# A change to a kernel

A Trainium2 kernel in raw Bass. Each change is traced through the code before it is run; then its result is given, and at the end why.

## The inputs

From the reference program:

~~~python
kernel_name = 'mk_macaron_d1_jaxref_r8_19df3a'
~~~

The reference program's inputs, by name, type and shape:

~~~text
L0_attn_x: float32 [2, 1024, 256]
L0_attn_Wq: float32 [256, 256]
L0_attn_Wk: float32 [256, 256]
L0_attn_Wv: float32 [256, 256]
L0_attn_Wo: float32 [256, 256]
L0_attn_Wg1: float32 [256, 16]
L0_attn_Wg2: float32 [16, 256]
L0_attn_norm_weight: float32 [256]
L0_ffn_gate_weight: float32 [32, 256]
L0_ffn_w1: float32 [32, 128, 256]
L0_ffn_w2: float32 [32, 256, 128]
L0_ffn_w3: float32 [32, 128, 256]
L0_ffn_sw1: float32 [256, 256]
L0_ffn_sw2: float32 [256, 256]
L0_ffn_sw3: float32 [256, 256]
~~~

## The kernel

This version passes the check below. Parts that the changes do not touch are left out, as marked.

~~~python
import numpy as np
import concourse.bass as bass
from concourse import mybir
from contextlib import ExitStack
F32 = mybir.dt.float32
F16 = mybir.dt.float16
I32 = mybir.dt.int32
ALU = mybir.AluOpType
ACT = mybir.ActivationFunctionType
AX = mybir.AxisListType
P = 128
B, N, H = 2, 1024, 256
T = B * N
NT = T // P
KC = H // P
E, I = 32, 128
NG, TOPG, TOPK = 8, 3, 6
EG = E // NG
SI = 256
HEADS, HD = 16, 16
HC = P // HD
CH = N // P
ST = (T * TOPG + NG * (P - 1)) // P
ST += ST % 2
ROW = H + E
LN_EPS, RMS_EPS = 1e-5, 1e-6
WG = KC * 2 * EG * I
SHIFT = E * H // WG
X_SCALE = 2.0 ** 11
R = 4
TB, KS = 512, SI // P
QKV = 3 * H + HEADS
def constant_layout():
    parts = [("ident", P), ("before", P), ("iota", P), ("token", NT), ("rank0", NT), ("block", P),
             ("head", HC), ("decay_k", HEADS), ("decay_c", KC), ("decay_q", KC * P), ("cos", CH * HD), ("sin", CH * HD), ("decay", HEADS * P)]
    at, where = 0, {}
    for name, width in parts:
        where[name] = (at, width)
        at += width
    return where, at
CONST, CONST_W = constant_layout()
def wait(eng, sem, value):
    if not (isinstance(value, int) and value <= 0):
        eng.wait_ge(sem, value)
def last_of(value, most):
    return min(value, most) if isinstance(value, int) else value
def hold(eng, sem, value, held):
    wait(eng, sem, value)
    eng.sem_inc(held, 1)
class Chain:
    def __init__(self, eng, sem):
        self.eng, self.sem, self.n, self.k = eng, sem, 0, 0
    def __call__(self, ins):
        self.n, self.k = self.n + 1, self.k + 1
        ins.then_inc(self.sem, 1)
        self.eng.wait_ge(self.sem, self.n)
    def loop(self, turns, steps, body, start=0):
        before = self.n
        with self.eng.Fori(start, start + turns) as it:
            self.n, self.k = it * steps + (before - start * steps), 0
            body(it)
            assert self.k == steps, (self.k, steps)
        self.n = before + turns * steps
def program(nc, x_in, w13_in, w2_in, gate_in, sw13_in, sw2_in, wqkv_in, wg2_in, wo_in, nw_in,
            const_in, out, table, y_table):
    ctx = ExitStack()
    with ctx:
        def sb(name, shape, dt=F32):
            return ctx.enter_context(nc.sbuf_tensor(name, shape, dt))
        def sem(name):
            return ctx.enter_context(nc.semaphore(name))
        bank = [ctx.enter_context(nc.psum_tensor(f"bank{i}", [P, 512], F32)) for i in range(8)]
# ... lines 73 to 76 left out
        def half13(g, part):
            return g * 2 * WG + part * WG
        def raw13(g):
            return weights[:, (g + SHIFT) * WG:(g + SHIFT + 1) * WG]
# ... lines 81 to 83 left out
        def piece(width):
            nonlocal at
            at += width
            return small[:, at - width:at]
# ... lines 88 to 90 left out
        half, eps_ln, eps_rms = sb("half", [P, HEADS]), sb("eps_ln", [P, 1]), sb("eps_rms", [P, HEADS])
        def c(name, a=0, b=None):
            o, w = CONST[name]
            return const[:, o + a:o + (w if b is None else b)]
        ident = c("ident")
        s_c, s_small, s_big = sem("s_c"), sem("s_small"), sem("s_big")
        s_held = sem("s_held")
        ch, chp = Chain(nc.vector, sem("s_ch")), Chain(nc.gpsimd, sem("s_chp"))
        s_x = [sem(f"s_x{q}") for q in range(4)]
        s_raw = [sem(f"s_raw{q}") for q in range(NG // 2)]
        N_SMALL = 7
# ... lines 102 to 124 left out
        def inverse_root(chp, out, value, width, eps, ready):
            chp(nc.gpsimd.tensor_tensor(out[:, 0:width], value, eps, ALU.add))
            nc.gpsimd.tensor_tensor(out[:, 0:width], out[:, 0:width], half[:, 0:width], ALU.pow).then_inc(ready, 1)
        def normalise(out, i, mv, rs):
            return nc.vector.tensor_scalar(out, x[:, bass.ds(i * H, H)], mv[:, 0:1], rs[:, 0:1],
                                           ALU.subtract, ALU.mult)
        def ffn(f, then):
            with ExitStack() as mem:
                def sb(name, shape, dt=F32):
                    return mem.enter_context(nc.sbuf_tensor(f"{name}_{f}", shape, dt))
                def sem(name):
                    return ctx.enter_context(nc.semaphore(f"{name}_{f}"))
                slots = sb("slots", [P, ST], I32)
                combine = sb("combine", [P, NT * TOPG], I32)
                group = sb("group", [P, ST], I32)
                route(f, sem, slots, combine, group)
                experts(f, sem, slots, group)
                then(combine)
        def route(f, sem, slots, combine, group):
            with ExitStack() as mem:
                def sb(name, shape, dt=F32):
                    return mem.enter_context(nc.sbuf_tensor(f"{name}_{f}", shape, dt))
# ... lines 147 to 157 left out
                exponent, w_scale = sb("exponent", [P, 1], I32), sb("w_scale", [P, 1], I32)
                s_d, s_e, s_wt, s_wst = sem("s_d"), sem("s_e"), sem("s_wt"), sem("s_wst")
                s_gm, s_pos, s_oh, s_idx = sem("s_gm"), sem("s_pos"), sem("s_oh"), sem("s_idx")
                s_ones, s_h, s_hc, s_g, s_y, s_yc, s_xa = (
                    sem(n) for n in ("s_ones", "s_h", "s_hc", "s_g", "s_y", "s_yc", "s_xa"))
                E16, G16, W3 = NT * E, NT * NG, NT * TOPG
                sc, msk, t1, t2, wts, ones = (sb(n, [P, E16]) for n in ("sc", "msk", "t1", "t2", "wts", "ones"))
                top, red, red2 = sb("top", [P, NT * 8]), sb("red", [P, NT]), sb("red2", [P, NT])
# ... lines 166 to 178 left out
                bTs, bYs = (bank[0], bank[2]), (bank[0], bank[1])
                def v3(ap, k):
                    return ap.rearrange("p (t k) -> p t k", k=k)
                def wide(ap, k):
                    return ap.unsqueeze(2).broadcast_to([P, ap.shape[1], k])
                with nc.Block() as block:
                    @block.sync
                    def _(sp):
                        if f == 0:
                            load_all(sp)
                        for u in range(R):
                            sp.sem_inc(s_st[u], 16)
                        with sp.Fori(0, NT // R) as it:
                            for u in range(R):
                                wait(sp, s_xn, it * R + u + 1)
                                sp.dma_start(table[bass.ds((it * R + u) * P, P), 0:H], xn[u][:, :]
                                             ).then_inc(s_st[u], 16)
                        if f == 0:
                            load_w13(sp)
                            load_w2(sp, s_lo)
                        wait(sp, s_wt, 1)
                        sp.dma_start(table.rearrange("(t p) r -> p t r", p=P)[:, :, H:ROW], v3(wts[:, :], E)
                                     ).then_inc(s_wst, 16)
                        for u in range(R):
                            wait(sp, s_st[u], NT // R * 16 + 16)
                        wait(sp, s_wst, 16)
                    @block.gpsimd
                    def _(pool):
                        if f == 0:
                            nc.gpsimd.memset(half[:, :], -0.5)
                            nc.gpsimd.memset(eps_ln[:, :], LN_EPS)
                            chp(nc.gpsimd.memset(eps_rms[:, :], RMS_EPS))
                        def rstd(i, u):
                            wait(pool, s_var, i + 1)
                            inverse_root(chp, rs[u], mv[u][:, 1:2], 1, eps_ln[:, :], s_rstd)
                        rstd(0, 0)
                        rstd(1, 1)
                        def body(it):
                            for u in range(R):
                                rstd(it * R + u + 2, (u + 2) % R)
                        chp.loop(NT // R - 1, R, body)
                        rstd(NT - 2, R - 2)
                        rstd(NT - 1, R - 1)
                        for it in range(T // TB + 1):
                            if it < T // TB:
                                wait(pool, s_hc, it + 1)
                                wait(pool, s_y, it * 4 - 4)
                                nc.gpsimd.tensor_tensor(gTs[it % 2][:, :], s1[:, :], s3[:, :], ALU.mult).then_inc(s_g, 1)
                            for i in range(max(it * 4 - 4, 0), it * 4):
                                wait(pool, s_yc, i + 1)
                                nc.gpsimd.tensor_tensor(x[:, i * H:(i + 1) * H], x[:, i * H:(i + 1) * H],
                                                        ys[i % 2][:, :], ALU.add).then_inc(s_xa, 1)
                    @block.scalar
                    def _(act):
                        act.sem_inc(s_xt, 2)
                        with act.Fori(0, NT // R) as it:
                            for u in range(R):
                                i = it * R + u
                                wait(act, s_tr, i + 1 + R)
                                wait(act, s_lg, i + 1)
                                nc.scalar.copy(xt[u][:, :], bTs[u % 2][:, 0:H]).then_inc(s_xt1, 1)
                                nc.scalar.copy(xnT[:, :].rearrange("p (c t) -> p c t", c=KC)[:, :, bass.ds(i * P, P)],
                                               bTs[u % 2][:, 0:H].rearrange("p (c t) -> p c t", c=KC)).then_inc(s_xt, 1)
                        wait(act, s_d, 1)
                        nc.scalar.activation(sc[:, :], t1[:, :], ACT.Exp).then_inc(s_e, 1)
                        def evacuate(it):
                            wait(act, s_h, it + 1)
                            wait(act, s_g, it)
                            for k in range(KS):
                                nc.scalar.activation(s1[:, k * TB:(k + 1) * TB], bH[k][:, :], ACT.Silu)
                            for k in range(KS):
                                last = nc.scalar.copy(s3[:, k * TB:(k + 1) * TB], bH[KS + k][:, :])
                            last.then_inc(s_hc, 1)
                        def output(it, u):
                            i = it * 4 + u
                            wait(act, s_y, i + 1)
                            wait(act, s_xa, i - 1)
                            nc.scalar.mul(ys[u % 2][:, :], bYs[u % 2][:, 0:H], 0.5).then_inc(s_yc, 1)
                        def square(g):
                            wait(act, s_raw[g // 2], 32)
                            nc.scalar.activation(w13[:, g * WG:(g + 1) * WG], raw13(g), ACT.Square,
                                                 accum_out=squares[:, g:g + 1]).then_inc(s_sq, 1)
                        def high(g):
                            wait(act, s_scale, 1)
                            wait(act, s_lo, g - SHIFT + 1)
                            nc.scalar.activation(w13[:, half13(g, 0):half13(g, 0) + WG], raw13(g), ACT.Copy,
                                                 scale=w_scale[:, :].bitcast(F32)).then_inc(s_hi, 1)
                        for it in range(T // TB):
                            evacuate(it)
                            for u in range(4):
                                if it:
                                    output(it - 1, u)
                                if f == 0:
                                    (square if it < 2 else high)(it % 2 * 4 + u)
                        for u in range(4):
                            output(T // TB - 1, u)
                    @block.vector
                    def _(dve):
# ... lines 277 to 287 left out
                        if f == 0:
                            for q in range(1, NT // R):
                                wait(dve, s_x[q], 16)
                        def body(it):
                            for u in range(R):
                                statistics(dve, ch, it * R + u + 2, st[(u + 2) % R], mv[(u + 2) % R], s_var)
                                norm(it * R + u, u, it)
# ... lines 295 to 300 left out
                        nc.vector.tensor_copy(before16[:, :], c("before"))
                        nc.vector.tensor_copy(iota16[:, :], c("iota"))
                        nc.vector.memset(ones16[:, :], 1.0)
                        nc.vector.memset(ones[:, :], 1.0).then_inc(s_ones, 1)
                        wait(dve, s_ones, 1)
                        wait(dve, s_lg, NT + R)
                        lg = v3(bL[:, 0:E16], E)
                        ch(nc.vector.tensor_reduce(red[:, :], lg, AX.X, ALU.max))
# ... lines 309 to 314 left out
                        def scales():
# ... lines 316 to 319 left out
                            nc.vector.tensor_scalar(w_scale[:, :], exponent[:, :], -2.0 ** 23, 204 * 2.0 ** 23,
                                                    ALU.mult, ALU.add).then_inc(s_scale, 1)
                            ch(nc.vector.tensor_scalar(h_scale[:, :], exponent[:, :], 2.0 ** 23, 39 * 2.0 ** 23,
                                                       ALU.mult, ALU.add))
# ... lines 324 to 352 left out
                        ch(nc.vector.tensor_scalar(inti[:, 0:NG], inti[:, 0:NG], 7, None, ALU.arith_shift_right))
                        ch(nc.vector.tensor_copy(start[:, :], inti[:, 0:NG]))
                        ch(nc.vector.tensor_tensor_scan(end[:, :], ones[:, 0:NG], start[:, :], 0.0, ALU.mult, ALU.add))
                        ch(nc.vector.tensor_tensor(start[:, :], end[:, :], start[:, :], ALU.subtract))
                        ch(nc.vector.tensor_scalar(start[:, :], start[:, :], float(P), None, ALU.mult))
                        ch(nc.vector.tensor_tensor(v3(slot[:, :], NG), v3(bPos[:, 0:G16], NG),
                                                   start[:, :].unsqueeze(1).broadcast_to([P, NT, NG]), ALU.add))
# ... lines 360 to 419 left out
                    def _(pe):
# ... lines 421 to 447 left out
                        def shared_in(it, m):
                            if it == 0 and m == 0:
                                wait(pe, s_xt, NT + 2)
                                wait(pe, s_small, N_SMALL * 16)
                            wait(pe, s_hc, it)
                            for k in range(KC):
                                last = nc.tensor.matmul(
# ... lines 455 to 457 left out
                            if m == 2 * KS - 1:
                                last.then_inc(s_h, 1)
                        def shared_out(it, u):
                            wait(pe, s_g, it + 1)
                            wait(pe, s_yc, it * 4 + u - 1)
                            for k in range(KS):
                                last = nc.tensor.matmul(bYs[u % 2][:, 0:H], gTs[it % 2][:, k * TB + u * P:k * TB + (u + 1) * P],
                                                        sw2[:, k * H:(k + 1) * H],
                                                        start=(k == 0), stop=(k == KS - 1))
                            last.then_inc(s_y, 1)
                        def ranks():
                            wait(pe, s_gm, 1)
# ... lines 470 to 492 left out
                        pieces += [(shared_out, T // TB - 1, u) for u in range(4)]
                        def some(n):
                            for piece, it, part in pieces[:n]:
                                piece(it, part)
                            del pieces[:n]
                        some(8)
                        ranks()
                        some(2)
                        for i in range(NT):
                            if f == 0 and i == NT // 2:
                                wait(pe, s_sq, NG)
                                nc.tensor.matmul(bPos[:, 0:NG], ones[:, 0:P], squares[:, :], start=True, stop=True
                                                 ).then_inc(s_sum, 1)
                            tokens_of_slots(i)
                            some(1 if f == 0 else i % 2)
                        some(len(pieces))
        def experts(f, sem, slots, group):
            with ExitStack() as mem:
                def sb(name, shape, dt=F32):
                    return mem.enter_context(nc.sbuf_tensor(f"{name}_{f}", shape, dt))
                rows = [sb(f"rows{u}", [P, ROW]) for u in range(R)]
                window = [sb(f"window{u}", [P, R], I32) for u in range(2)]
                xh, xl = ([sb(f"{n}{u}", [P, H], F16) for u in range(2)] for n in ("exh", "exl"))
                s1 = [sb(f"es{u}", [P, EG * I]) for u in range(2)]
                g = [sb(f"eg{u}", [P, EG * I]) for u in range(2)]
                gT = [sb(f"egT{u}", [P, EG * I]) for u in range(2)]
                y = [sb(f"ey{u}", [P, H]) for u in range(R)]
                s_win = sem("s_win")
                s_rows = [sem(f"s_rows{u}") for u in range(R)]
                s_free = sem("s_free")
                s_xp, s_xh, s_xt, s_h, s_s, s_g, s_gp, s_gt, s_yp, s_y = (
                    sem(n) for n in ("e_xp", "e_xh", "e_xt", "e_h", "e_s", "e_g", "e_gp", "e_gt", "e_yp", "e_y"))
# ... lines 525 to 527 left out
                with nc.Block() as block:
                    @block.gpsimd
                    def _(pool):
                        with pool.Fori(0, ST // (2 * R)) as it:
                            for w in range(2):
                                nc.gpsimd.tensor_copy(window[w][:, :], slots[:, bass.ds(it * 2 * R + w * R, R)]
                                                      ).then_inc(s_win, 1)
                                wait(pool, s_win, it * 2 + w + 1)
                                for u in range(R):
                                    hold(pool, s_free, it * 2 * R + w * R + u + 1, s_held)
                                    pool.indirect_dma_start(
                                        out=rows[u][:, :], out_offset=None, in_=table,
                                        in_offset=bass.IndirectOffsetOnAxis(ap=window[w][:, u:u + 1], axis=0)
                                    ).then_inc(s_rows[u], 16)
                    @block.tensor
                    def _(pe):
                        def weights(t):
                            return pe.value_load(group[0:1, bass.ds(t, 1)], min_val=0, max_val=NG - 1)
                        def transpose_in(t, u, q):
                            wait(pe, s_rows[u], (q + 1) * 16)
                            wait(pe, s_xt, t + 1)
                            for k in range(KC):
                                last = nc.tensor.transpose(bX[:, k * P:(k + 1) * P],
                                                           rows[u][:, k * P:(k + 1) * P], ident)
                            last.then_inc(s_xp, 1)
                        def up(t, u):
                            gr = weights(t)
                            wait(pe, s_xt, t + 2)
                            wait(pe, s_g, t + 1)
                            for m, b in enumerate((bH1[u % 2], bH3[u % 2])):
                                for k in range(KC):
                                    for x16, part in ((xh, 0), (xh, 1), (xl, 0)):
                                        last = nc.tensor.matmul(
                                            b[:, :], x16[u % 2][:, k * P:(k + 1) * P],
                                            w13[:, bass.ds(gr * (2 * WG) + (part * WG + (k * 2 + m) * EG * I), EG * I)],
                                            start=(k == 0 and x16 is xh and part == 0),
                                            stop=(k == KC - 1 and x16 is xl))
                            last.then_inc(s_h, 1)
                        def transpose_mid(t, u):
                            wait(pe, s_g, t + 3)
                            wait(pe, s_gt, t + 1)
                            for k in range(EG):
                                last = nc.tensor.transpose(bG[:, k * I:(k + 1) * I],
                                                           g[u % 2][:, k * I:(k + 1) * I], ident)
                            last.then_inc(s_gp, 1)
                        def down(t, u):
                            gr = weights(t)
                            wait(pe, s_gt, t + 2)
                            wait(pe, s_y, t + 1)
                            for k in range(EG):
                                last = nc.tensor.matmul(bY[:, 0:H], gT[u % 2][:, k * I:(k + 1) * I],
                                                        w2[:, bass.ds(gr * EG * H + k * H, H)],
                                                        start=(k == 0), stop=(k == EG - 1))
                            last.then_inc(s_yp, 1)
                        def step(t, u, q, mid=True, out=True, ahead=True):
                            if ahead:
                                transpose_in(t + 1, (u + 1) % R, q + (u == R - 1))
                            up(t, u)
                            if mid:
                                transpose_mid(t - 1, u - 1)
                            if out:
                                down(t - 2, u - 2)
                        transpose_in(0, 0, 0)
                        wait(pe, s_big, SHIFT * 16)
                        for t in range(R):
                            step(t, t, 0, t > 0, t > 1)
                        with pe.Fori(1, ST // R - 1) as it:
                            for u in range(R):
                                step(it * R + u, u, it)
                        for u in range(R):
                            step(ST - R + u, u, ST // R - 1, ahead=(u < R - 1))
                        transpose_mid(ST - 1, R - 1)
                        down(ST - 2, 0)
                        down(ST - 1, 1)
                    @block.scalar
                    def _(act):
                        act.sem_inc(s_y, 1)
                        def copy_in(t, u):
                            wait(act, s_xp, t + 1)
                            wait(act, s_h, t - 1)
                            nc.scalar.activation(xh[u % 2][:, :], bX[:, 0:H], ACT.Copy, scale=X_SCALE).then_inc(s_xh, 1)
                        def step(t, u, yq, out=True, tile=True, ahead=True):
                            if tile and ahead:
                                copy_in(t + 1, u + 1)
                            if tile:
                                wait(act, s_h, t + 1)
                                wait(act, s_g, t + 1)
                                nc.scalar.activation(s1[u % 2][:, :], bH1[u % 2][:, :], ACT.Silu,
                                                     scale=h_scale[:, :].bitcast(F32)).then_inc(s_s, 1)
                            if out:
                                wait(act, s_yp, t - 1)
                                wait(act, s_yst[(u - 2) % R], yq * 16 + 16)
                                nc.scalar.copy(y[(u - 2) % R][:, :], bY[:, 0:H]).then_inc(s_y, 1)
                        copy_in(0, 0)
                        for t in range(R):
                            step(t, t, 0, t > 1)
                        with act.Fori(1, ST // R - 1) as it:
                            for u in range(R):
                                step(it * R + u, u, it - (u < 2))
                        for u in range(R):
                            step(ST - R + u, u, ST // R - 1 - (u < 2), ahead=u < R - 1)
                        step(ST, 0, ST // R - 1, tile=False)
                        step(ST + 1, 1, ST // R - 1, tile=False)
                    @block.vector
                    def _(dve):
                        dve.sem_inc(s_g, 2)
                        dve.sem_inc(s_gt, 1)
                        dve.sem_inc(s_xt, 1)
                        dve.sem_inc(s_free, R)
                        def low_in(t, u):
                            wait(dve, s_xh, t + 1)
                            wait(dve, s_h, t - 1)
                            nc.vector.scalar_tensor_tensor(xl[u % 2][:, :], bX[:, 0:H], X_SCALE, xh[u % 2][:, :],
                                                           ALU.mult, ALU.subtract).then_inc(s_xt, 1)
                        def product(t, u):
                            gr = dve.value_load(group[0:1, bass.ds(t, 1)], min_val=0, max_val=NG - 1)
                            wait(dve, s_s, t + 1)
                            wait(dve, s_gp, t - 1)
                            for k in range(EG):
                                last = nc.vector.scalar_tensor_tensor(
                                    g[u % 2][:, k * I:(k + 1) * I], s1[u % 2][:, k * I:(k + 1) * I],
                                    rows[u][:, bass.ds(gr * EG + (H + k), 1)], bH3[u % 2][:, k * I:(k + 1) * I],
                                    ALU.mult, ALU.mult)
                            last.then_inc(s_g, 1)
                            wait(dve, s_g, t + 3)
                            dve.sem_inc(s_free, 1)
                        def copy_mid(t, u):
                            wait(dve, s_gp, t + 1)
                            wait(dve, s_yp, t - 1)
                            nc.vector.tensor_copy(gT[u % 2][:, :], bG[:, :]).then_inc(s_gt, 1)
                        def step(t, u, ahead=True, mid=True):
                            if ahead:
                                low_in(t + 1, u + 1)
                            product(t, u)
                            if mid:
                                copy_mid(t - 1, u - 1)
                        low_in(0, 0)
                        for t in range(R):
                            step(t, t, mid=t > 0)
                        with dve.Fori(1, ST // R - 1) as it:
                            for u in range(R):
                                step(it * R + u, u)
                        for u in range(R):
                            step(ST - R + u, u, ahead=u < R - 1)
                        copy_mid(ST - 1, 1)
                    @block.sync
                    def _(sp):
                        for u in range(R):
                            sp.sem_inc(s_yst[u], 16)
                        with sp.Fori(0, ST // R) as it:
                            for u in range(R):
                                wait(sp, s_y, it * R + u + 2)
                                sp.dma_start(y_table[bass.ds((it * R + u) * P, P), :], y[u][:, :]
                                             ).then_inc(s_yst[u], 16)
                        for u in range(R):
                            wait(sp, s_yst[u], ST // R * 16 + 16)
        def gather_back(combine):
            f = 1
            def sem(name):
                return ctx.enter_context(nc.semaphore(name))
            with ExitStack() as mem:
                rows = [mem.enter_context(nc.sbuf_tensor(f"back{u}_{f}", [P, H], F32)) for u in range(2 * TOPG)]
                window = [mem.enter_context(nc.sbuf_tensor(f"bwin{u}_{f}", [P, TOPG], I32)) for u in range(2)]
                s_win, s_add, s_out = sem("b_win"), sem("b_add"), sem("s_out")
                s_rows = [sem(f"b_rows{u}") for u in range(2)]
                with nc.Block() as block:
                    @block.gpsimd
                    def _(pool):
                        with pool.Fori(0, NT // 2) as it:
                            for u in range(2):
                                wait(pool, s_add, it * 2 + u + 1)
                                nc.gpsimd.tensor_copy(window[u][:, :], combine[:, bass.ds((it * 2 + u) * TOPG, TOPG)]
                                                      ).then_inc(s_win, 1)
                                hold(pool, s_win, it * 2 + u + 1, s_held)
                                for k in range(TOPG):
                                    pool.indirect_dma_start(
                                        out=rows[u * TOPG + k][:, :], out_offset=None, in_=y_table,
                                        in_offset=bass.IndirectOffsetOnAxis(ap=window[u][:, k:k + 1], axis=0)
                                    ).then_inc(s_rows[u], 16)
                    @block.vector
                    def _(dve):
                        dve.sem_inc(s_add, 2)
                        def body(it):
                            for u in range(2):
                                xs = x[:, bass.ds((it * 2 + u) * H, H)]
                                wait(dve, s_rows[u], (it + 1) * TOPG * 16)
                                for k in range(TOPG):
                                    ch(nc.vector.tensor_tensor(xs, xs, rows[u * TOPG + k][:, :], ALU.add))
                                dve.sem_inc(s_add, 1)
                        ch.loop(NT // 2, 2 * TOPG, body)
                    @block.sync
                    def _(sp):
                        with sp.Fori(0, NT) as i:
                            wait(sp, s_add, i + 3)
                            sp.dma_start(out[bass.ds(i * P, P), :], x[:, bass.ds(i * H, H)]).then_inc(s_out, 16)
                        wait(sp, s_out, NT * 16)
        def attention(combine):
            with ExitStack() as mem:
                def sb(name, shape, dt=F32):
                    return mem.enter_context(nc.sbuf_tensor(f"{name}_a", shape, dt))
                def pair(name, width, rows=P):
                    return [sb(f"{name}{b}", [rows, width]) for b in range(B)]
                def sem(name):
                    return ctx.enter_context(nc.semaphore(f"a_{name}"))
                st, mv, rstd, window = pair("st", 6), pair("mv", 2), pair("rstd", 1), [
                    mem.enter_context(nc.sbuf_tensor(f"awin{b}", [P, TOPG], I32)) for b in range(B)]
# ... lines 734 to 746 left out
                bXT, bQK, bV, bGate, bTT, bS, bO = bank[0], bank[1], bank[2], bank[3], bank[4], bank[5:7], bank[7]
                def heads(ap):
                    return ap.rearrange("p (h d) -> p h d", d=HD)
                HEADS_AT = (0, 2, 1, 3)
                def run(stages, loop):
                    def step(n, b):
                        for stage, ahead in stages:
                            m, c = n + (b + ahead) // B, (b + ahead) % B
                            if not isinstance(m, int) or 0 <= m < CH:
                                stage(m, c, m * B + c)
# ... lines 757 to 761 left out
                with nc.Block() as block:
                    @block.tensor
                    def _(pe):
                        def loop(first, end, body):
                            with pe.Fori(first, end) as n:
                                body(n)
# ... lines 768 to 857 left out
                    def _(act):
                        def loop(first, end, body):
                            with act.Fori(first, end) as n:
                                body(n)
# ... lines 862 to 902 left out
                    @block.gpsimd
                    def _(pool):
                        for s in (swap_ok, kd_ok, qd_ok):
                            pool.sem_inc(s, 2)
                        def gather_rows(n, b, j):
                            hold(pool, s_add, j + 1, s_held)
                            nc.gpsimd.tensor_copy(window[b][:, :], combine[:, bass.ds((n + b * CH) * TOPG, TOPG)]
                                                  ).then_inc(s_win, 1)
                            hold(pool, s_win, j + 1, s_held)
                            for k in range(TOPG):
                                pool.indirect_dma_start(
                                    out=back[k][b][:, :], out_offset=None, in_=y_table,
                                    in_offset=bass.IndirectOffsetOnAxis(ap=window[b][:, k:k + 1], axis=0)
                                ).then_inc(s_back[b], 16)
                        def rstd_x(n, b, j):
                            wait(pool, s_var, j + 1)
                            inverse_root(chp, rstd[b], mv[b][:, 1:2], 1, eps_ln[:, :], s_rstd)
                        def swapped(n, b, j):
                            wait(pool, qk_ok, j + 3)
                            hold(pool, rot_ok, j + 1, s_held)
                            for a in range(2):
                                o, i = a * HD // 2, (1 - a) * HD // 2
                                s = const[:, bass.ds(n * HD + (CONST["sin"][0] + o), HD // 2)]
                                last = nc.gpsimd.tensor_tensor(
                                    heads(swap[b][:, :])[:, :, o:o + HD // 2], heads(qk[b][:, :])[:, :, i:i + HD // 2],
                                    s.unsqueeze(1).broadcast_to([P, 2 * HEADS, HD // 2]), ALU.mult)
                            last.then_inc(swap_ok, 1)
                        def decayed_k(n, b, j):
                            wait(pool, rot_ok, j + 3)
                            wait(pool, o_ok, j + 1)
                            nc.gpsimd.tensor_tensor(heads(kd[b][:, :]), heads(rot[b][:, H:2 * H]),
                                                    c("decay_k").unsqueeze(2).broadcast_to([P, HEADS, HD]), ALU.mult
                                                    ).then_inc(kd_ok, 1)
                        def decayed_q(n, b, j):
                            wait(pool, qt_ok, j + 2)
                            wait(pool, o_ok, j + 1)
                            nc.gpsimd.tensor_tensor(qd[b][:, :], qT[b][:, :], c("decay_q"), ALU.mult).then_inc(qd_ok, 1)
                        def rms(n, b, j):
                            wait(pool, ms_ok, j + 1)
                            inverse_root(chp, rs[b], ms[b][:, :], HEADS, eps_rms[:, :], rs_ok)
                        run([(decayed_q, -1), (swapped, 0), (gather_rows, 3), (decayed_k, 0), (rstd_x, 2), (rms, -1)],
                            lambda first, end, body: chp.loop(end - first, 2 * B, body, first))
# ... lines 945 to 1011 left out
                        def add(n, b, j):
                            wait(dve, wo_ok, j + 3)
                            xs = x[:, bass.ds((n + b * CH) * H, H)]
                            nc.vector.tensor_tensor(xs, xs, bGate[:, 0:H], ALU.add).then_inc(xa_ok, 1)
# ... lines 1016 to 1021 left out
def constants():
# ... lines 1023 to 1032 left out
    values = {
        "ident": np.eye(P), "before": (p[:, None] < p[None, :]), "iota": np.tile(p, (P, 1)),
        "token": p[:, None] + P * np.arange(NT)[None, :],
        "rank0": np.tile(TOPG * np.arange(NT) + 1, (P, 1)),
# ... lines 1037 to 1048 left out
def kernel(**inputs):
# ... lines 1050 to 1052 left out
    def rows(m, chunks):
        return m.reshape(chunks, P, -1).transpose(1, 0, 2).reshape(P, -1)
# ... lines 1055 to 1070 left out
    args = [nc.dram_tensor("in_" + k, v.shape, F32, kind="ExternalInput").ap() for k, v in arrays.items()]
    args.append(nc.dram_tensor("out_x", (T, H), F32, kind="ExternalOutput").ap())
    args.append(nc.dram_tensor("token_table", (T, ROW), F32, kind="Internal").ap())
    args.append(nc.dram_tensor("slot_table", (ST * P, H), F32, kind="Internal").ap())
# ... lines 1075 to 1078 left out
~~~

## The check

Each version is built for the chip and then run in the instruction-level simulator with its race detector on. The run must end, and the outputs must be finite and agree with the reference within bounds. A version can fail by a data race, a semaphore race, a deadlock, NaN or inf, wrong values, a read of memory that it has not written, or a refusal by the build. The simulator fills memory that was never written with NaN and refuses most reads of bytes that still belong to an earlier tile. The race detector takes semaphore waits and drains, with what follows from them, as order. Queue order serves between TensorE's matmuls and transposes, except in the row-tile case below; on another engine it does not order a compute instruction's write after an earlier compute instruction's read, whatever the distance. It also counts as data races, when nothing orders them, two engines on one PSUM bank and 32-partition quadrant, reads included; two matmuls from different row tiles of one tiling mode into one bank and quadrant; and two Pool instructions in which different Q7 cores both read or both write the same 16 partitions, the cores being counted from each operand's start partition. A wait on an engine's compute instruction covers its earlier compute instructions. Most reads of SBUF or PSUM bytes last written under another tensor's name are refused, padding included.

## Change 1, to the kernel above

~~~diff
--- before.py
+++ after.py
@@ -21,13 +21,14 @@
 HC = P // HD
 CH = N // P
 ST = (T * TOPG + NG * (P - 1)) // P
-ST += ST % 2
+ST += -ST % 8
 ROW = H + E
 LN_EPS, RMS_EPS = 1e-5, 1e-6
 WG = KC * 2 * EG * I
 SHIFT = E * H // WG
 X_SCALE = 2.0 ** 11
 R = 4
+RX = 8
 TB, KS = 512, SI // P
 QKV = 3 * H + HEADS
 def constant_layout():
@@ -95,6 +96,7 @@
         ident = c("ident")
         s_c, s_small, s_big = sem("s_c"), sem("s_small"), sem("s_big")
         s_held = sem("s_held")
+        s_rows = [sem(f"s_rows{u}") for u in range(RX)]
         ch, chp = Chain(nc.vector, sem("s_ch")), Chain(nc.gpsimd, sem("s_chp"))
         s_x = [sem(f"s_x{q}") for q in range(4)]
         s_raw = [sem(f"s_raw{q}") for q in range(NG // 2)]
@@ -137,10 +139,13 @@
                 slots = sb("slots", [P, ST], I32)
                 combine = sb("combine", [P, NT * TOPG], I32)
                 group = sb("group", [P, ST], I32)
-                route(f, sem, slots, combine, group)
-                experts(f, sem, slots, group)
-                then(combine)
-        def route(f, sem, slots, combine, group):
+                ends = sb("ends", [P, NG], I32)
+                route(f, sem, slots, combine, group, ends)
+                early = [sb(f"early{k}", [P, NT * H]) for k in range(TOPG - 1)] if f else []
+                s_early = [sem(f"s_early{k}") for k in range(TOPG - 1)] if f else []
+                experts(f, sem, slots, group, combine, ends, early, s_early)
+                then(combine, early, s_early)
+        def route(f, sem, slots, combine, group, ends):
             with ExitStack() as mem:
                 def sb(name, shape, dt=F32):
                     return mem.enter_context(nc.sbuf_tensor(f"{name}_{f}", shape, dt))
@@ -158,8 +163,8 @@
                 exponent, w_scale = sb("exponent", [P, 1], I32), sb("w_scale", [P, 1], I32)
                 s_d, s_e, s_wt, s_wst = sem("s_d"), sem("s_e"), sem("s_wt"), sem("s_wst")
                 s_gm, s_pos, s_oh, s_idx = sem("s_gm"), sem("s_pos"), sem("s_oh"), sem("s_idx")
-                s_ones, s_h, s_hc, s_g, s_y, s_yc, s_xa = (
-                    sem(n) for n in ("s_ones", "s_h", "s_hc", "s_g", "s_y", "s_yc", "s_xa"))
+                s_h, s_hc, s_g, s_y, s_yc, s_xa = (
+                    sem(n) for n in ("s_h", "s_hc", "s_g", "s_y", "s_yc", "s_xa"))
                 E16, G16, W3 = NT * E, NT * NG, NT * TOPG
                 sc, msk, t1, t2, wts, ones = (sb(n, [P, E16]) for n in ("sc", "msk", "t1", "t2", "wts", "ones"))
                 top, red, red2 = sb("top", [P, NT * 8]), sb("red", [P, NT]), sb("red2", [P, NT])
@@ -301,8 +306,7 @@
                         nc.vector.tensor_copy(before16[:, :], c("before"))
                         nc.vector.tensor_copy(iota16[:, :], c("iota"))
                         nc.vector.memset(ones16[:, :], 1.0)
-                        nc.vector.memset(ones[:, :], 1.0).then_inc(s_ones, 1)
-                        wait(dve, s_ones, 1)
+                        ch(nc.vector.memset(ones[:, :], 1.0))
                         wait(dve, s_lg, NT + R)
                         lg = v3(bL[:, 0:E16], E)
                         ch(nc.vector.tensor_reduce(red[:, :], lg, AX.X, ALU.max))
@@ -353,6 +357,7 @@
                         ch(nc.vector.tensor_scalar(inti[:, 0:NG], inti[:, 0:NG], 7, None, ALU.arith_shift_right))
                         ch(nc.vector.tensor_copy(start[:, :], inti[:, 0:NG]))
                         ch(nc.vector.tensor_tensor_scan(end[:, :], ones[:, 0:NG], start[:, :], 0.0, ALU.mult, ALU.add))
+                        nc.vector.tensor_copy(ends[:, :], end[:, :])
                         ch(nc.vector.tensor_tensor(start[:, :], end[:, :], start[:, :], ALU.subtract))
                         ch(nc.vector.tensor_scalar(start[:, :], start[:, :], float(P), None, ALU.mult))
                         ch(nc.vector.tensor_tensor(v3(slot[:, :], NG), v3(bPos[:, 0:G16], NG),
@@ -495,9 +500,9 @@
                             for piece, it, part in pieces[:n]:
                                 piece(it, part)
                             del pieces[:n]
-                        some(8)
+                        some(4)
                         ranks()
-                        some(2)
+                        some(6)
                         for i in range(NT):
                             if f == 0 and i == NT // 2:
                                 wait(pe, s_sq, NG)
@@ -506,11 +511,11 @@
                             tokens_of_slots(i)
                             some(1 if f == 0 else i % 2)
                         some(len(pieces))
-        def experts(f, sem, slots, group):
+        def experts(f, sem, slots, group, combine, ends, early, s_early):
             with ExitStack() as mem:
                 def sb(name, shape, dt=F32):
                     return mem.enter_context(nc.sbuf_tensor(f"{name}_{f}", shape, dt))
-                rows = [sb(f"rows{u}", [P, ROW]) for u in range(R)]
+                rows = [sb(f"rows{u}", [P, ROW]) for u in range(RX)]
                 window = [sb(f"window{u}", [P, R], I32) for u in range(2)]
                 xh, xl = ([sb(f"{n}{u}", [P, H], F16) for u in range(2)] for n in ("exh", "exl"))
                 s1 = [sb(f"es{u}", [P, EG * I]) for u in range(2)]
@@ -518,7 +523,7 @@
                 gT = [sb(f"egT{u}", [P, EG * I]) for u in range(2)]
                 y = [sb(f"ey{u}", [P, H]) for u in range(R)]
                 s_win = sem("s_win")
-                s_rows = [sem(f"s_rows{u}") for u in range(R)]
+                turns = f * (ST // RX)
                 s_free = sem("s_free")
                 s_xp, s_xh, s_xt, s_h, s_s, s_g, s_gp, s_gt, s_yp, s_y = (
                     sem(n) for n in ("e_xp", "e_xh", "e_xt", "e_h", "e_s", "e_g", "e_gp", "e_gt", "e_yp", "e_y"))
@@ -528,23 +533,32 @@
                 with nc.Block() as block:
                     @block.gpsimd
                     def _(pool):
-                        with pool.Fori(0, ST // (2 * R)) as it:
-                            for w in range(2):
-                                nc.gpsimd.tensor_copy(window[w][:, :], slots[:, bass.ds(it * 2 * R + w * R, R)]
+                        with pool.Fori(0, ST // RX) as it:
+                            for w in range(RX // R):
+                                nc.gpsimd.tensor_copy(window[w][:, :], slots[:, bass.ds(it * RX + w * R, R)]
                                                       ).then_inc(s_win, 1)
                                 wait(pool, s_win, it * 2 + w + 1)
                                 for u in range(R):
-                                    hold(pool, s_free, it * 2 * R + w * R + u + 1, s_held)
+                                    hold(pool, s_free, it * RX + w * R + u + 1, s_held)
                                     pool.indirect_dma_start(
-                                        out=rows[u][:, :], out_offset=None, in_=table,
+                                        out=rows[w * R + u][:, :], out_offset=None, in_=table,
                                         in_offset=bass.IndirectOffsetOnAxis(ap=window[w][:, u:u + 1], axis=0)
-                                    ).then_inc(s_rows[u], 16)
+                                    ).then_inc(s_rows[w * R + u], 16)
+                        for k in range(len(early)):
+                            end = pool.value_load(ends[0:1, NG - TOPG + k:NG - TOPG + k + 1], min_val=0, max_val=ST)
+                            hold(pool, s_y, end + (R + 1), s_held)
+                            for i in range(NT):
+                                pool.indirect_dma_start(
+                                    out=early[k][:, i * H:(i + 1) * H], out_offset=None, in_=y_table,
+                                    in_offset=bass.IndirectOffsetOnAxis(
+                                        ap=combine[:, i * TOPG + k:i * TOPG + k + 1], axis=0)
+                                ).then_inc(s_early[k], 16)
                     @block.tensor
                     def _(pe):
                         def weights(t):
                             return pe.value_load(group[0:1, bass.ds(t, 1)], min_val=0, max_val=NG - 1)
                         def transpose_in(t, u, q):
-                            wait(pe, s_rows[u], (q + 1) * 16)
+                            wait(pe, s_rows[u], (q + turns + 1) * 16)
                             wait(pe, s_xt, t + 1)
                             for k in range(KC):
                                 last = nc.tensor.transpose(bX[:, k * P:(k + 1) * P],
@@ -581,7 +595,7 @@
                             last.then_inc(s_yp, 1)
                         def step(t, u, q, mid=True, out=True, ahead=True):
                             if ahead:
-                                transpose_in(t + 1, (u + 1) % R, q + (u == R - 1))
+                                transpose_in(t + 1, (u + 1) % RX, q + (u == RX - 1))
                             up(t, u)
                             if mid:
                                 transpose_mid(t - 1, u - 1)
@@ -589,14 +603,14 @@
                                 down(t - 2, u - 2)
                         transpose_in(0, 0, 0)
                         wait(pe, s_big, SHIFT * 16)
-                        for t in range(R):
+                        for t in range(RX):
                             step(t, t, 0, t > 0, t > 1)
-                        with pe.Fori(1, ST // R - 1) as it:
-                            for u in range(R):
-                                step(it * R + u, u, it)
-                        for u in range(R):
-                            step(ST - R + u, u, ST // R - 1, ahead=(u < R - 1))
-                        transpose_mid(ST - 1, R - 1)
+                        with pe.Fori(1, ST // RX - 1) as it:
+                            for u in range(RX):
+                                step(it * RX + u, u, it)
+                        for u in range(RX):
+                            step(ST - RX + u, u, ST // RX - 1, ahead=(u < RX - 1))
+                        transpose_mid(ST - 1, RX - 1)
                         down(ST - 2, 0)
                         down(ST - 1, 1)
                     @block.scalar
@@ -619,13 +633,13 @@
                                 wait(act, s_yst[(u - 2) % R], yq * 16 + 16)
                                 nc.scalar.copy(y[(u - 2) % R][:, :], bY[:, 0:H]).then_inc(s_y, 1)
                         copy_in(0, 0)
-                        for t in range(R):
-                            step(t, t, 0, t > 1)
-                        with act.Fori(1, ST // R - 1) as it:
-                            for u in range(R):
-                                step(it * R + u, u, it - (u < 2))
-                        for u in range(R):
-                            step(ST - R + u, u, ST // R - 1 - (u < 2), ahead=u < R - 1)
+                        for t in range(RX):
+                            step(t, t, (t - 2) // R, t > 1)
+                        with act.Fori(1, ST // RX - 1) as it:
+                            for u in range(RX):
+                                step(it * RX + u, u, it * (RX // R) + (u - 2) // R)
+                        for u in range(RX):
+                            step(ST - RX + u, u, (ST - RX + u - 2) // R, ahead=u < RX - 1)
                         step(ST, 0, ST // R - 1, tile=False)
                         step(ST + 1, 1, ST // R - 1, tile=False)
                     @block.vector
@@ -633,7 +647,7 @@
                         dve.sem_inc(s_g, 2)
                         dve.sem_inc(s_gt, 1)
                         dve.sem_inc(s_xt, 1)
-                        dve.sem_inc(s_free, R)
+                        dve.sem_inc(s_free, RX)
                         def low_in(t, u):
                             wait(dve, s_xh, t + 1)
                             wait(dve, s_h, t - 1)
@@ -662,13 +676,13 @@
                             if mid:
                                 copy_mid(t - 1, u - 1)
                         low_in(0, 0)
-                        for t in range(R):
+                        for t in range(RX):
                             step(t, t, mid=t > 0)
-                        with dve.Fori(1, ST // R - 1) as it:
-                            for u in range(R):
-                                step(it * R + u, u)
-                        for u in range(R):
-                            step(ST - R + u, u, ahead=u < R - 1)
+                        with dve.Fori(1, ST // RX - 1) as it:
+                            for u in range(RX):
+                                step(it * RX + u, u)
+                        for u in range(RX):
+                            step(ST - RX + u, u, ahead=u < RX - 1)
                         copy_mid(ST - 1, 1)
                     @block.sync
                     def _(sp):
@@ -681,47 +695,45 @@
                                              ).then_inc(s_yst[u], 16)
                         for u in range(R):
                             wait(sp, s_yst[u], ST // R * 16 + 16)
-        def gather_back(combine):
-            f = 1
+                        sp.sem_inc(s_y, R)
+        def gather_back(combine, early, s_early):
+            last = TOPG - 1
             def sem(name):
                 return ctx.enter_context(nc.semaphore(name))
             with ExitStack() as mem:
-                rows = [mem.enter_context(nc.sbuf_tensor(f"back{u}_{f}", [P, H], F32)) for u in range(2 * TOPG)]
-                window = [mem.enter_context(nc.sbuf_tensor(f"bwin{u}_{f}", [P, TOPG], I32)) for u in range(2)]
-                s_win, s_add, s_out = sem("b_win"), sem("b_add"), sem("s_out")
+                rows = [mem.enter_context(nc.sbuf_tensor(f"back{u}", [P, H], F32)) for u in range(2)]
+                s_add, s_out = sem("b_add"), sem("s_out")
                 s_rows = [sem(f"b_rows{u}") for u in range(2)]
                 with nc.Block() as block:
                     @block.gpsimd
                     def _(pool):
-                        with pool.Fori(0, NT // 2) as it:
-                            for u in range(2):
-                                wait(pool, s_add, it * 2 + u + 1)
-                                nc.gpsimd.tensor_copy(window[u][:, :], combine[:, bass.ds((it * 2 + u) * TOPG, TOPG)]
-                                                      ).then_inc(s_win, 1)
-                                hold(pool, s_win, it * 2 + u + 1, s_held)
-                                for k in range(TOPG):
-                                    pool.indirect_dma_start(
-                                        out=rows[u * TOPG + k][:, :], out_offset=None, in_=y_table,
-                                        in_offset=bass.IndirectOffsetOnAxis(ap=window[u][:, k:k + 1], axis=0)
-                                    ).then_inc(s_rows[u], 16)
+                        for i in range(NT):
+                            wait(pool, s_add, i - 1)
+                            pool.indirect_dma_start(
+                                out=rows[i % 2][:, :], out_offset=None, in_=y_table,
+                                in_offset=bass.IndirectOffsetOnAxis(
+                                    ap=combine[:, i * TOPG + last:i * TOPG + last + 1], axis=0)
+                            ).then_inc(s_rows[i % 2], 16)
                     @block.vector
                     def _(dve):
-                        dve.sem_inc(s_add, 2)
-                        def body(it):
-                            for u in range(2):
-                                xs = x[:, bass.ds((it * 2 + u) * H, H)]
-                                wait(dve, s_rows[u], (it + 1) * TOPG * 16)
-                                for k in range(TOPG):
-                                    ch(nc.vector.tensor_tensor(xs, xs, rows[u * TOPG + k][:, :], ALU.add))
-                                dve.sem_inc(s_add, 1)
-                        ch.loop(NT // 2, 2 * TOPG, body)
+                        def add(i, row):
+                            xs = x[:, i * H:(i + 1) * H]
+                            return nc.vector.tensor_tensor(xs, xs, row, ALU.add)
+                        for k in range(last):
+                            wait(dve, s_early[k], NT * 16)
+                            for i in range(NT):
+                                tail = add(i, early[k][:, i * H:(i + 1) * H])
+                            ch(tail)
+                        for i in range(NT):
+                            wait(dve, s_rows[i % 2], (i // 2 + 1) * 16)
+                            add(i, rows[i % 2][:, :]).then_inc(s_add, 1)
                     @block.sync
                     def _(sp):
                         with sp.Fori(0, NT) as i:
-                            wait(sp, s_add, i + 3)
+                            wait(sp, s_add, i + 1)
                             sp.dma_start(out[bass.ds(i * P, P), :], x[:, bass.ds(i * H, H)]).then_inc(s_out, 16)
                         wait(sp, s_out, NT * 16)
-        def attention(combine):
+        def attention(combine, early, s_early):
             with ExitStack() as mem:
                 def sb(name, shape, dt=F32):
                     return mem.enter_context(nc.sbuf_tensor(f"{name}_a", shape, dt))
~~~

### Trace

1. Hunks in order.
- `ST += -ST % 8`, and new `RX = 8`.
- `s_rows` moves to program scope with 8 semaphores.
- `ends` (I32, [P, 8]) is added; for `f = 1` there are also `early0/1` ([P, 4096] F32) and `s_early0/1`.
- `s_ones` is dropped, and the `ones` memset goes through `ch`.
- A copy of `end` into `ends` is added.
- The PE pieces 8/2 around `ranks()` become 4/6.
- `rows` in `experts` grows to 8 slots, and `turns = f * (ST // RX)` is new.
- The Pool gathers use 8 slots; two groups of 16 gathers from `y_table` follow.
- The PE, ACT and DVE loops go by 8, with new `yq` values; `s_free` starts at 8.
- Sync ends with `sp.sem_inc(s_y, R)`.
- `gather_back` is rewritten without windows. `attention` takes more arguments.

2. Sizes. (6144 + 1016) // 128 = 55. The old rule gives 56, and the new one gives 55 + 1 = 56. `ST // RX` is 7 and `ST // R` is 14, so no tile is dropped.

3. Is `s_rows` right across both ffn calls? Each slot receives 7 gathers per call, so call 0 ends at 112. In call 1, the first wait is (0 + 7 + 1) * 16 = 128. On PE, t = 7 asks for `transpose_in(8, 0, 1)`. The loop runs it = 1..5 (t = 8..47), and the tail takes t = 48..55 with q = 6. The last transpose is tile 55, slot 7, wait (6 + 7 + 1) * 16 = 224 = 14 * 16. Exact. The next gather into a slot needs `s_free`, so one gather per slot is in flight.

4. Row reuse: `s_free` starts at 8, and tile 8 waits for 9, which is product 0. Product 0 follows `s_s`, hence the PE reads of that row through `s_h`. The wait on `s_g` before `dve.sem_inc(s_free, 1)` covers product 0's own read. Closed.

5. Index windows. `window[0]` is written for tiles 0..3 and again for tiles 8..11. Which wait orders the second write after gathers 0..3? Formerly the hold of tile 7 asked `s_free >= 8` with a start of 4, so product 3 was done. Now 8 is the starting value, so that wait proves nothing about gathers 0..3. What remains is `wait(pool, s_win, it * 2 + w + 1)`: value 2 belongs to the copy into `window[1]`, issued on Pool after gathers 0..3. A wait on an engine's compute instruction covers its earlier compute instructions. The Trainium skill's DMA page says a Pool DMA is SWDGE: Q7 cores compute the descriptors, and the SDMA engines then move the data. If the offsets are read in that Pool instruction, the wait covers the read. If the detector gives the offset read to the asynchronous transfer, the write is unordered. The same holds for every later pair (group 4 after group 2). This stays the weakest place so far.

6. ACT `yq`. Tile τ = t - 2 needs slot τ % 4 stored τ // 4 times, on top of the initial 16. For t = 2..7 the value is 0,0,0,0,1,1. In the loop, it = 3, u = 0 has t = 24, τ = 22, 22 // 4 = 5, and the code gives 3 * 2 - 1 = 5. The tail u = 0 has 46 // 4 = 11. The last two steps use 13 for τ = 54, 55. All agree. The parities `u % 2` survive since 8 is even, and `(u - 2) % R` stays τ % 4.

7. Does the hold on `s_y` prove the stores? ACT starts `s_y` at 1, so the copy of tile τ raises it to τ + 2. The value `end + 5` is the copy of tile end + 3. That copy waited for the store of tile end - 1 from its slot, and the three copies before it waited for end - 2, end - 3 and end - 4. Hence all tiles below `end` are in DRAM. If end = 56, the need is 61. ACT gives 57, and Sync adds 4 after the final `s_yst` waits. Sync's increment follows every ACT copy through the stores, so two sources cannot meet one wait in different orders, and no cycle forms.

8. Are columns k = 0, 1 complete by `end[5]`, `end[6]`? `rank0` is 3t + 1, a running rank, which fits choices in ascending group order: the first of three groups is at most 5, the second at most 6. The deciding lines are left out.

9. `ends`: `end` is complete through `ch` before the copy, and the following `ch` wait covers the copy. Pool loads it in a later block. The values are small integers converted to I32. Closed.

10. While early gathers run, Sync still stores later tiles into `y_table`. Real indices point below `end`, so no byte is shared. Only a detector that counts the whole `in_=y_table` as read would see a conflict; the printed lines do not decide this.

11. `s_ones`: its printed wait was on DVE, and `ch` gives the same completion wait. Other readers of `ones` on PE come after `s_sq` or `s_gm`, both of which arrive later. The 4/6 split keeps 10 pieces before `tokens_of_slots(0)`, and 18 pieces before the `s_sq` wait. `shared_in(0, m)` has four parts, so `s_h` reaches 1 before `ranks()`. The remaining bank assignments are left out.

12. `gather_back`. Gather i waits for `s_add >= i - 1`; at i = 2 that is 1, so add 0 has read `rows[0]`. At i = 15 the add waits (7 + 1) * 16 = 128 = 8 gathers. The early waits ask 256 = 16 * 16, the full total, so no partial count is trusted. Adds for one k touch disjoint columns, and `ch(tail)` orders the next k. Sync waits i + 1 with no initial increment, up to 16. Closed.

13. Lifetimes: `early` and `combine` belong to the ffn stack and outlive `then(...)`, so in-flight gathers keep their bytes. `back{u}` has other bytes and a block boundary before it. Every byte of `early` is written by gathers of [P, 256].

14. Space: `rows` adds 4 * 1152 = 4608 bytes and `early` adds 32768, allocated after route's tensors are freed. The total cannot be formed. Semaphores: -2 (`s_ones`), -8 + 8 (`s_rows`), +2, -1 (`b_win`), so one fewer. The Pool operands are SBUF and DRAM only.

15. Weighing: no count disagrees, and the hand-off of `s_y` is exact. The riskiest new access is the second write of `window[0]`, closed by `wait(pool, s_win, it * 2 + w + 1)` if the offset read belongs to the Pool instruction. The early reads of `y_table` beside stores come next. The forecast is a pass, with a data race as the main alternative.

Verdict before the run: it passes the check (chance of passing: 57 in 100).

### Result

The version failed with a data race.

~~~text
RaceCondition: Single-core race (core 0)
WRITE(window0_0) without proper synchronization with prior op READ(window0_0) that updates s_rows0 to 16, but this WRITE only waited on s_rows0 >= 0.
Prior Instruction I-1199 :  PL DMACopy out=[dt.float32@rows0_0_set:[[288, 128], [1, 288]]] in=[dt.float32@token_table_set:[[288, 2048], [1, 288]], dt.int32@window0_0_set:[[4, 128], [1, 1]], R[Pool_last_index_1197]] queue=qPoolDynamic mode=Copy oob_is_err=True cce_op=AluOpType.bypass single_packet=False ant_dge_precooked=False  update:S[s_rows0]+=16
Current Instruction I-1181 :  PL TensorCopy out=[dt.int32@window0_0_set:[[4, 128], [1, 4]]] in=[dt.int32@slots_0_set:R[Pool_tmp_1186][[56, 128], [1, 4]]]  update:S[s_win_0]++1
~~~

## Trying a fix

Step 5: gather I-1199 reads `window0_0` until `s_rows0` is 16; copy I-1181 waited only on `s_rows0 >= 0`. `dve.sem_inc(s_free, RX)` emptied the old hold. Products through tile it * 8 + w * 4 - 5 must finish first: `s_free >= it * 8 + w * 4 + 4`.

~~~diff
--- before.py
+++ after.py
@@ -536,4 +536,5 @@
                         with pool.Fori(0, ST // RX) as it:
                             for w in range(RX // R):
+                                wait(pool, s_free, it * RX + w * R + R)
                                 nc.gpsimd.tensor_copy(window[w][:, :], slots[:, bass.ds(it * RX + w * R, R)]
                                                       ).then_inc(s_win, 1)
~~~

`s_free` reaches it * 8 + w * 4 + 4 only after the products of the window's four earlier tiles, which follow their `s_rows` waits, so both windows are free. The first turn asks 4 and 8 of a starting 8. No deadlock: the products need transposes only up to tile it * 8 + w * 4 - 4, already gathered. No space is added. The remaining risk is the early gathers, whose `in_=y_table` may count as a read of the whole table beside later stores. Chance of passing: 72 in 100.

The patched version passed the check.

The run confirms the write order on `window0_0` and that no early read of `y_table` was objected to; the patched version was not run on a chip. The patch cures the fault but adds more order than needed. "Products through tile it * 8 + w * 4 - 5 must finish first" is too strong: those tiles' landed gathers suffice. After the first turn, each group's first gather now waits for three more products, giving up part of the deeper prefetch.

## Why change 1 failed

In the check, a gather's offset read belongs to the DMA, so only an order that follows its completion semaphore frees the index buffer; a later Pool copy's `s_win` says nothing of it. Before the change, the hold's lag of four products gave that order, since each product follows PE work that waited on the landed row.

Chip harm is unclear and not run. The Trainium skill's DMA page has Q7 cores compute the descriptors; when they read the offsets stays open.

The trace in hindsight. Step 5 had the place and the arithmetic, "that wait proves nothing about gathers 0..3", then let "A wait on an engine's compute instruction covers its earlier compute instructions" stand in. It named the other reading, and step 15 forecast a pass on the kinder one. The printed code showed that a gather signals only through `.then_inc(s_rows[w * R + u], 16)`. The Trainium skill's DMA page, under "Two DMAs through the same engine are not ordered", names the completion semaphore as the ordering an author has. No wait reaching Pool carried those increments to the copy.

Step 11 takes the order of the first pieces as known, though the list is partly left out; that claim was unsupported. The other recounted numbers hold, among them 224 for the last `s_rows` wait, 61 for `s_y` and one semaphore fewer. Step 10's open point, early reads of `y_table` beside stores, is unchanged in the patched version and was not objected to.

To carry over. When a ring is deepened and its free semaphore starts higher, recheck every smaller buffer that relied on the old lag, such as a gather's index window. When Pool does the rewrite, count its reuse safe only if a wait or an explicit drain on Pool before the rewrite implies the gather's own completion semaphore.
